# A change to a kernel

A Trainium2 kernel in raw Bass for eight cores. Each change is traced through the code before it is run; then its result is given, and at the end why.

## The inputs

From the reference program:

~~~python
kernel_name = 'mk_prb_d1_jaxref_2048_1448e3'
def setup_inputs(seed: int = 0):
    np.random.seed(seed)
    _w = jnp.asarray
    def _L0_attn_setup():
        import jax, jax.numpy as jnp
        import numpy as np
        B, T, D, S = (8, 4096, 2048, 64)
        key = jax.random.key(seed)
        ks = jax.random.split(key, 7)
        sd_in = 1.0 / np.sqrt(D)
        sd_s = 1.0 / np.sqrt(S)
        x = jax.random.normal(ks[0], (B, T, D), jnp.float32)
        Wa = jax.random.uniform(ks[1], (S, D), jnp.float32, -sd_in, sd_in)
        ba = jax.random.uniform(ks[2], (S,), jnp.float32, -sd_in, sd_in)
        Wb = jax.random.uniform(ks[3], (S, D), jnp.float32, -sd_in, sd_in)
        bb = jax.random.uniform(ks[4], (S,), jnp.float32, -sd_in, sd_in)
        Wout = jax.random.uniform(ks[5], (D, S), jnp.float32, -sd_s, sd_s)
        bout = jax.random.uniform(ks[6], (D,), jnp.float32, -sd_s, sd_s)
        return {'x': x, 'Wa': Wa, 'ba': ba, 'Wb': Wb, 'bb': bb, 'Wout': Wout, 'bout': bout}
    _L0_attn_in = _L0_attn_setup()
    def _L0_ffn_setup():
        import jax, jax.numpy as jnp
        import numpy as np
        B, S, D_IN, D_OUT = (4, 2048, 2048, 2048)
        EPS = 1e-10
        key = jax.random.key(seed)
        kx, kw, kb = jax.random.split(key, 3)
        x = jax.random.normal(kx, (B, S, D_IN), dtype=jnp.float32)
        weight = jax.random.normal(kw, (D_OUT, D_IN), dtype=jnp.float32) * 0.02
        bias = jax.random.normal(kb, (D_OUT,), dtype=jnp.float32) * 0.02
        return {'x': x, 'weight': weight, 'bias': bias}
    _L0_ffn_in = _L0_ffn_setup()
    _d = {
        "L0_attn_x": _L0_attn_in["x"],
        "L0_attn_Wa": _L0_attn_in["Wa"],
        "L0_attn_ba": _L0_attn_in["ba"],
        "L0_attn_Wb": _L0_attn_in["Wb"],
        "L0_attn_bb": _L0_attn_in["bb"],
        "L0_attn_Wout": _L0_attn_in["Wout"],
        "L0_attn_bout": _L0_attn_in["bout"],
        "L0_ffn_weight": _L0_ffn_in["weight"],
        "L0_ffn_bias": _L0_ffn_in["bias"],
    }
    _x0 = _d["L0_attn_x"]
    _d["L0_attn_x"] = jax.random.normal(jax.random.fold_in(jax.random.key(seed), 1), (8, 4096, 2048), dtype=_x0.dtype)
    del _x0
    return _d
~~~

## The kernel

This version passes the check below.

~~~python
import numpy as np
from contextlib import ExitStack
import concourse.bass as bass
import concourse.mybir as mybir
from concourse.bass_utils import run_bass_kernel_spmd
F32 = mybir.dt.float32
BF16 = mybir.dt.bfloat16
F16 = mybir.dt.float16
I32 = mybir.dt.int32
I16 = mybir.dt.int16
AF = mybir.ActivationFunctionType
OP = mybir.AluOpType
AX = mybir.AxisListType
T, D, S = 4096, 2048, 64
TT = 128
NT = T // TT
NCH = D // 128
NQ = 4
QW = D // NQ
NBANK = 6
NP = NT // 2
HD = D // 2
HC = NCH // 2
NSX = 6
MAGIC = 0x5F3759DF
INV_WN = 1.0 / (D * D)
EPS_W = 1e-10
EPS_LN = 1e-5
ABS_ACT = [c for c in range(NCH - 1) if c % 2 == 0]
ABS_DVE = [c for c in range(NCH - 1) if c % 2 == 1]
N_AA = len(ABS_ACT) + 2
N_AD = len(ABS_DVE) + 2
RND_DVE = [0, 4, 8, 12, 15]
RND_ACT = [c for c in range(NCH) if c not in RND_DVE]
PLAIN = ([(1, 2)] + [(0, q) for q in range(NQ)] + [(1, 0), (1, 1), (1, 3)]
         + [(2, q) for q in range(NQ)] + [(3, 2), (3, 3), (3, 0), (3, 1)])
NPL = len(PLAIN)
NFIRST = 7
PBANK = [6] + [i % NBANK for i in range(NPL - 1)]
SLOTS = [("X", "A11", "B11", None, 0, 0), ("Z", "A12", "B21", "ha0", 0, 0),
         ("X", "S2", "T2", None, 1, 0), ("Y", "S3", "T3", None, 1, 1),
         ("X", "S1", "T1", "hb1", 1, 1), ("Y", "A22", "T4", "hb0", 1, 0),
         ("X", "S4", "B22", "hd", 0, 1)]
NSL = 2 * len(SLOTS)
def unit_no(p, k):
    return NPL + NSL * (p - 2) + k + 1
def last_use(t):
    if t < 4:
        return 1 + max(i for i, (tt, _) in enumerate(PLAIN) if tt == t)
    return unit_no(t // 2, 3 if t % 2 == 0 else 11)
ORD = list(range(6)) + [t for n in range(3, NP) for t in (2 * n + 1, 2 * n)]
POS = {t: i for i, t in enumerate(ORD)}
TURNED = 6
def build():
    nc = bass.Bass("TRN2", target_bir_lowering=False)
    x_d = nc.dram_tensor("x", [T, D], F32, kind="ExternalInput").ap()
    wt_d = nc.dram_tensor("wt", [D, D], F32, kind="ExternalInput").ap()
    wab_d = nc.dram_tensor("wab", [128, NCH * 128], F32, kind="ExternalInput").ap()
    bab_d = nc.dram_tensor("bab", [128, 1], F32, kind="ExternalInput").ap()
    wo_d = nc.dram_tensor("wo", [S, D], F32, kind="ExternalInput").ap()
    bo_d = nc.dram_tensor("bo", [1, D], F32, kind="ExternalInput").ap()
    bi_d = nc.dram_tensor("bi", [1, D], F32, kind="ExternalInput").ap()
    idn_d = nc.dram_tensor("idn", [128, 128], F16, kind="ExternalInput").ap()
    y_d = nc.dram_tensor("y", [T, D], F32, kind="ExternalOutput").ap()
    with ExitStack() as est:
        e = est.enter_context
        def sb(name, shape, dt):
            return e(nc.sbuf_tensor(name, shape, dt))
        def sem(name):
            return e(nc.semaphore(name))
        wbuf = sb("wbuf", [128, NCH * D], F32)
        wab = sb("wab_s", [128, NCH * 128], BF16)
        wocv = sb("wocv", [65, D], BF16)
        sx = sb("sx", [128, NSX * D], F32)
        xnT = sb("xnT", [128, 4 * D], F16)
        hA = sb("hA", [65, 4 * TT], BF16)
        hD = sb("hD", [128, 2 * TT], BF16)
        sa = sb("sa", [64, 2 * TT], F32)
        sb0 = sb("sb0", [64, 2 * TT], F32)
        hs = sb("hs", [64, 2 * TT], F32)
        h_in = sb("h_in", [64, 1], F32)
        bab = sb("bab_s", [128, 1], F32)
        sidn = sb("sidn", [128, 128], F16)
        ones = sb("ones", [128, 128], F32)
        acc = sb("acc", [128, N_AA + N_AD], F32)
        tot = sb("tot", [128, 1], F32)
        scl = sb("scl", [128, 1], F32)
        inv = sb("inv", [128, 1], F32)
        ninv = sb("ninv", [128, 1], F32)
        bst = sb("bst", [128, 2 * 24], F32)
        mv = sb("mv", [128, 4 * 2], F32)
        msq = sb("msq", [128, 2], F32)
        uu = sb("uu", [128, 2], F32)
        yr = sb("yr", [128, 4], F32)
        p1r = sb("p1r", [128, 4], F32)
        nmr = sb("nmr", [128, 4], F32)
        magic = sb("magic", [128, 2], I32)
        two_i = sb("two_i", [128, 2], I32)
        shi = sb("shi", [128, 2], I32)
        pu = e(nc.psum_tensor("pu", [128, NBANK * QW], F32))
        pt = e(nc.psum_tensor("pt", [128, QW], F32))
        pab = e(nc.psum_tensor("pab", [128, 512], F32))
        s_x = [sem(f"s_x{i}") for i in range(NSX)]
        s_st = [sem(f"s_st{i}") for i in range(NSX)]
        s_w = [sem(f"s_w{c}") for c in range(NCH)]
        s_wl = sem("s_wl")
        s_idn = sem("s_idn")
        s_bab = sem("s_bab")
        s_bo = sem("s_bo")
        s_bi = sem("s_bi")
        s_wabl = sem("s_wabl")
        s_wol = sem("s_wol")
        s_wo2 = sem("s_wo2")
        s_brow = sem("s_brow")
        s_ms = sem("s_ms")
        s_aa = sem("s_aa")
        s_ad = sem("s_ad")
        s_sum = sem("s_sum")
        s_inv = sem("s_inv")
        s_hrow = sem("s_hrow")
        s_rnd = sem("s_rnd")
        s_rnv = sem("s_rnv")
        s_tern = sem("s_tern")
        s_T = sem("s_T")
        s_S = sem("s_S")
        s_mv = sem("s_mv")
        s_stats = sem("s_stats")
        s_xnb = sem("s_xnb")
        s_tr = sem("s_tr")
        s_xnT = sem("s_xnT")
        s_dt = sem("s_dt")
        s_ab = sem("s_ab")
        s_tanh = sem("s_tanh")
        s_scan = sem("s_scan")
        s_hsb = sem("s_hsb")
        s_unit = sem("s_unit")
        s_ev = sem("s_ev")
        s_v = sem("s_v")
        block = e(nc.Block())
        ptr = pt[:, :].bitcast(F16)
        def wslot(c):
            return wbuf[:, c * D:(c + 1) * D]
        wh = wbuf[:, :].bitcast(F16)
        def wpart(c, lo, hi):
            return wh[:, 2 * D * c + lo:2 * D * c + hi]
        def wpair(c, lo, hi):
            return wh[:, 2 * D * c:2 * D * (c + 2)].rearrange(
                "p (c w) -> p c w", c=2)[:, :, lo:hi]
        wint = xnT[:, 3 * D:4 * D].bitcast(I16)
        wo2 = wpart(5, HD, D).bitcast(BF16)
        xnb = wpair(6, HD, D)
        def xs(t, lo=0, hi=D):
            return sx[:, (t % NSX) * D + lo:(t % NSX) * D + hi]
        def xT(t, lo=0, hi=D):
            return xnT[:, (t % 4) * D + lo:(t % 4) * D + hi]
        def bank(b):
            if b == NBANK:
                return pt[:, :]
            return pu[:, b * QW:(b + 1) * QW]
        def sfac(n, i):
            c = {1: 0, 2: 1, 3: 2, 4: 3 + n % 2}[i]
            return wpart(c, HD, D)
        def left(p, name, c):
            if name == "A11":
                return xT(2 * p, 128 * c, 128 * (c + 1))
            if name == "A12":
                return xT(2 * p, HD + 128 * c, HD + 128 * (c + 1))
            if name == "A22":
                return xT(2 * p + 1, HD + 128 * c, HD + 128 * (c + 1))
            return sfac(p, int(name[1]))[:, 128 * c:128 * (c + 1)]
        def right(name, c, h):
            slot, lo = {"B11": (0, 0), "B21": (HC, 0), "B22": (HC, HD),
                        "T1": (0, D), "T2": (0, D + HD),
                        "T3": (HC, D), "T4": (HC, D + HD)}[name]
            return wpart(slot + c, lo + h * QW, lo + (h + 1) * QW)
        def slot_bank(p, k):
            x0, z0 = (0, 4) if p % 2 == 0 else (4, 0)
            return {"X": x0, "Y": 2, "Z": z0}[SLOTS[k // 2][0]] + k % 2
        def target(p, k):
            _, _, _, _, tile, half = SLOTS[k // 2]
            return 2 * p + tile, half * HD + (k % 2) * QW
        @block.sync
        def _(sync):
            def load(t):
                if t >= NSX:
                    sync.wait_ge(s_st[t % NSX], 32 * (t // NSX))
                sync.dma_start(out=xs(t), in_=x_d[TT * t:TT * (t + 1), :]
                               ).then_inc(s_x[t % NSX], 16)
            def store(t, lo, hi, evicted, inc=16):
                sync.wait_ge(s_ev, evicted)
                sync.dma_start(out=y_d[TT * t:TT * (t + 1), lo:hi], in_=xs(t, lo, hi)
                               ).then_inc(s_st[t % NSX], 16)
            def turn(t):
                sync.wait_ge(s_xnb, POS[t] + 1)
                sync.wait_ge(s_unit, last_use(t - 4))
                for half in range(2):
                    sync.dma_start_transpose(
                        out=xT(t, half * HD, (half + 1) * HD).rearrange(
                            "p (c w) -> p c w", c=HC),
                        in_=xnb[:, half, :]).then_inc(s_dt, 16)
            load(0)
            load(1)
            for c in range(NCH - 1):
                sync.dma_start(out=wslot(c),
                               in_=wt_d[128 * c:128 * (c + 1), :]
                               ).then_inc(s_w[c], 16)
            c = NCH - 1
            sync.dma_start(out=wbuf[:, c * D:c * D + HD],
                           in_=wt_d[128 * c:128 * (c + 1), 0:HD]).then_inc(s_w[c], 16)
            sync.dma_start(out=wbuf[:, c * D + HD:(c + 1) * D],
                           in_=wt_d[128 * c:128 * (c + 1), HD:D]).then_inc(s_wl, 16)
            load(2)
            load(3)
            sync.wait_ge(s_brow, 1)
            load(4)
            load(5)
            for t in range(4):
                store(t, 0, HD, last_use(t))
                store(t, HD, D, last_use(t))
                if t == 1:
                    load(7)
                    load(6)
            turn(7)
            for p in range(2, NP):
                n, m = p + 1, p + 2
                a, b = 2 * p, 2 * p + 1
                if m < NP:
                    load(2 * m + 1)
                if n < NP:
                    turn(2 * n)
                if m < NP:
                    load(2 * m)
                store(a, 0, HD, unit_no(p, 3))
                store(b, HD, D, unit_no(p, 9))
                if m < NP:
                    turn(2 * m + 1)
                store(b, 0, HD, unit_no(p, 11))
                if p + 1 < NP:
                    store(a, HD, D, unit_no(p, 13))
                else:
                    store(a, HD, HD + QW, unit_no(p, 12))
                    store(a, HD + QW, D, unit_no(p, 13))
            for i in range(NSX):
                tiles = len(range(i, NT, NSX))
                more = 16 if i == (NT - 2) % NSX else 0
                sync.wait_ge(s_st[i], 32 * tiles + more)
        @block.scalar
        def _(scalar):
            scalar.dma_start(out=sidn[:, :], in_=idn_d[:, :]).then_inc(s_idn, 16)
            scalar.dma_start(out=bab[:, :], in_=bab_d[:, :]).then_inc(s_bab, 16)
            scalar.dma_start(out=xs(4)[64:65, :], in_=bo_d[:, :]).then_inc(s_bo, 16)
            scalar.dma_start(out=xs(5)[64:65, :], in_=bi_d[:, :]).then_inc(s_bi, 16)
            def norm(t):
                scalar.wait_ge(s_stats, POS[t] + 1 if t >= TURNED or t in (2, 3) else
                               t // 2 * 2 + 2)
                if t == 3:
                    scalar.wait_ge(s_tern, NCH + 1)
                elif 4 <= t < TURNED:
                    scalar.wait_ge(s_unit, last_use(t - 4))
                i = t % 4
                if t < TURNED:
                    scalar.activation(xT(t), xs(t), AF.Identity, bias=nmr[:, i:i + 1],
                                      scale=yr[:, i:i + 1]).then_inc(s_xnb, 1)
                    return
                if POS[t] == TURNED:
                    scalar.wait_ge(s_T, 8)
                    scalar.wait_ge(s_unit, 14)
                else:
                    scalar.wait_ge(s_dt, 32 * (POS[t] - TURNED))
                two = xs(t).rearrange("p (h w) -> p h w", h=2)
                scalar.activation(xnb, two, AF.Identity, bias=nmr[:, i:i + 1],
                                  scale=yr[:, i:i + 1]).then_inc(s_xnb, 1)
            def resid(t):
                scalar.wait_ge(s_xnb, POS[t] + 1)
                i = t % 4
                scalar.activation(xs(t), xs(t), AF.Identity, bias=nmr[:, i:i + 1],
                                  scale=p1r[:, i:i + 1]).then_inc(s_v, 1)
            def evict_T(t, half):
                scalar.wait_ge(s_tr, 2 * POS[t] + half + 1)
                scalar.copy(xT(t, half * HD, (half + 1) * HD), ptr
                            ).then_inc(s_xnT, 1)
            def gates(n):
                scalar.wait_ge(s_ab, n + 1)
                if n >= 1:
                    scalar.wait_ge(s_scan, n)
                scalar.activation(sa[:, :], pab[0:64, 0:2 * TT], AF.Tanh,
                                  bias=bab[0:64, :])
                scalar.activation(sb0[:, :], pab[64:128, 0:2 * TT], AF.Tanh,
                                  bias=bab[64:128, :]).then_inc(s_tanh, 1)
            def states(n):
                scalar.wait_ge(s_scan, n + 1)
                if n >= 2:
                    scalar.wait_ge(s_unit, 8 * (n - 1) if n < 4 else
                                   unit_no(n - 2, NSL - 1))
                i = n % 2
                if n >= 2:
                    scalar.activation(hD[0:64, i * TT:(i + 1) * TT], hs[:, 0:TT],
                                      AF.Identity, bias=0.0, scale=inv[0:64, :])
                    scalar.activation(hD[64:128, i * TT:(i + 1) * TT], hs[:, TT:2 * TT],
                                      AF.Identity, bias=0.0, scale=ninv[0:64, :])
                scalar.activation(hA[0:64, 2 * i * TT:2 * (i + 1) * TT], hs[:, :],
                                  AF.Identity, bias=0.0, scale=inv[0:64, :]
                                  ).then_inc(s_hsb, 1)
            def absum(c, i, lo, hi):
                scalar.wait_ge(s_w[c], 16)
                if hi > HD and lo > 0:
                    scalar.wait_ge(s_wl, 16)
                if i >= 1:
                    scalar.wait_ge(s_aa, i)
                scalar.activation(pu[:, 0:hi - lo],
                                  wbuf[:, c * D + lo:c * D + hi], AF.Abs,
                                  accum_out=acc[:, i:i + 1]).then_inc(s_aa, 1)
            absum(0, 0, 0, D)
            norm(0)
            norm(1)
            absum(2, 1, 0, D)
            evict_T(0, 0)
            evict_T(0, 1)
            evict_T(1, 0)
            evict_T(1, 1)
            for i, c in enumerate(ABS_ACT):
                if i >= 2:
                    absum(c, i, 0, D)
                if i == 3:
                    resid(0)
                    resid(1)
            absum(NCH - 1, N_AA - 2, 0, QW)
            absum(NCH - 1, N_AA - 1, HD, HD + QW)
            scalar.wait_ge(s_inv, 1)
            scalar.wait_ge(s_bab, 16)
            for i, c in enumerate(RND_ACT):
                scalar.activation(wslot(c).bitcast(I16)[:, 0:D], wslot(c), AF.Identity,
                                  bias=0.0, scale=inv[:, :]).then_inc(s_rnd, 1)
                if i == 7:
                    gates(0)
            states(0)
            for n in range(1, NP):
                a, b = 2 * n, 2 * n + 1
                if n < TURNED // 2:
                    norm(a)
                    evict_T(a, 0)
                    norm(b)
                    evict_T(a, 1)
                    resid(a)
                    evict_T(b, 0)
                    evict_T(b, 1)
                    if n == 2:
                        norm(7)
                    resid(b)
                else:
                    norm(a)
                    resid(a)
                gates(n)
                states(n)
                if 4 <= n + 1 < NP:
                    norm(b + 2)
                if 3 <= n + 1 < NP:
                    resid(b + 2)
        @block.vector
        def _(vector):
            vector.memset(ones[:, :], 1.0)
            vector.memset(h_in[:, :], 0.0).then_inc(s_ms, 1)
            def stats(t):
                vector.wait_ge(s_x[t % NSX], 16 * (t // NSX + 1))
                lo = (t % 2) * 24
                for q in range(4):
                    vector.bn_stats(bst[:, lo + 6 * q:lo + 6 * q + 6],
                                    xs(t, 512 * q, 512 * (q + 1)))
                vector.drain()
                i = 2 * (t % 4)
                vector.bn_aggr(mv[:, i:i + 2], bst[:, lo:lo + 24]).then_inc(s_mv, 1)
            def scan(n):
                vector.wait_ge(s_tanh, n + 1)
                if n >= 1:
                    vector.wait_ge(s_hsb, n)
                vector.tensor_tensor_scan(hs[:, :], sa[:, :], sb0[:, :], h_in[:, 0:1],
                                          OP.mult, OP.add).then_inc(s_scan, 1)
                vector.drain()
                vector.tensor_copy(h_in[:, 0:1], hs[:, 2 * TT - 1:2 * TT])
            def add_to(out, b):
                vector.scalar_tensor_tensor(out, bank(b), scl[:, :], out,
                                            OP.mult, OP.add).then_inc(s_ev, 1)
            def plain(u):
                t, q = PLAIN[u]
                vector.wait_ge(s_v, POS[t] + 1)
                vector.wait_ge(s_unit, u + 1)
                add_to(xs(t, q * QW, (q + 1) * QW), PBANK[u])
            def take(p, k):
                t, lo = target(p, k)
                vector.wait_ge(s_v, POS[t] + 1)
                before = [j for j in range(k) if target(p, j) == (t, lo)]
                if before:
                    vector.wait_ge(s_ev, unit_no(p, before[-1]))
                vector.wait_ge(s_unit, unit_no(p, k))
                add_to(xs(t, lo, lo + QW), slot_bank(p, k))
            def absum(c, i, lo, hi):
                vector.wait_ge(s_w[c], 16)
                if hi > HD and lo > QW:
                    vector.wait_ge(s_wl, 16)
                vector.tensor_reduce(acc[:, N_AA + i:N_AA + i + 1],
                                     wbuf[:, c * D + lo:c * D + hi], axis=AX.X,
                                     op=OP.add, apply_absolute_value=True
                                     ).then_inc(s_ad, 1)
            def ternary(c):
                of = wint if c in RND_DVE else wslot(c).bitcast(I16)[:, 0:D]
                if c in RND_DVE:
                    vector.wait_ge(s_rnv, RND_DVE.index(c) + 2)
                else:
                    vector.wait_ge(s_rnd, RND_ACT.index(c) + 1)
                vector.tensor_scalar(wpart(c, 0, D), of, -1.0, 1.0,
                                     OP.max, OP.min).then_inc(s_tern, 1)
            def rounded(c):
                vector.wait_ge(s_tern, RND_DVE[RND_DVE.index(c) - 1] + 2)
                vector.tensor_scalar(wint, wslot(c), inv[:, :], None,
                                     OP.mult).then_inc(s_rnv, 1)
            def t1(c):
                vector.tensor_tensor(wpair(c, D, D + HD), wpair(c, HD, D),
                                     wpair(c, 0, HD), OP.subtract).then_inc(s_T, 1)
            def t3(c):
                vector.tensor_tensor(wpair(HC + c, D, D + HD), wpair(HC + c, HD, D),
                                     wpair(c, HD, D), OP.subtract).then_inc(s_T, 1)
            def t2(c):
                vector.tensor_tensor(wpair(c, D + HD, 2 * D), wpair(HC + c, D, D + HD),
                                     wpair(c, 0, HD), OP.add).then_inc(s_T, 1)
            def t4(c):
                vector.tensor_tensor(wpair(HC + c, D + HD, 2 * D), wpair(HC + c, 0, HD),
                                     wpair(c, D + HD, 2 * D), OP.subtract
                                     ).then_inc(s_T, 1)
            def s13(n):
                a, b = 2 * n, 2 * n + 1
                if n < TURNED // 2:
                    vector.wait_ge(s_xnT, 4 * n + 4)
                else:
                    vector.wait_ge(s_dt, 32 * (2 * n + 2 - TURNED))
                vector.tensor_tensor(sfac(n, 1), xT(b, 0, HD), xT(b, HD, D), OP.add
                                     ).then_inc(s_S, 1)
                vector.tensor_tensor(sfac(n, 3), xT(a, 0, HD), xT(b, 0, HD), OP.subtract
                                     ).then_inc(s_S, 1)
            def s2(n):
                vector.wait_ge(s_S, 4 * (n - 2) + 2)
                vector.tensor_tensor(sfac(n, 2), sfac(n, 1), xT(2 * n, 0, HD),
                                     OP.subtract).then_inc(s_S, 1)
            def s4(n):
                vector.wait_ge(s_S, 4 * (n - 2) + 3)
                vector.tensor_tensor(sfac(n, 4), xT(2 * n, HD, D), sfac(n, 2),
                                     OP.subtract).then_inc(s_S, 1)
            stats(0)
            stats(1)
            vector.wait_ge(s_bo, 16)
            vector.wait_ge(s_bi, 16)
            vector.tensor_tensor(wocv[64:65, :], xs(4)[64:65, :], xs(5)[64:65, :],
                                 OP.add).then_inc(s_brow, 1)
            for i, c in enumerate(ABS_DVE):
                absum(c, i, 0, D)
            absum(NCH - 1, N_AD - 2, QW, HD)
            absum(NCH - 1, N_AD - 1, HD + QW, D)
            vector.wait_ge(s_sum, 1)
            vector.reduce_sum(tot[:, :], pab[:, 256:256 + N_AA + N_AD], axis=AX.X)
            vector.drain()
            vector.tensor_scalar(scl[:, :], tot[:, :], INV_WN, EPS_W, OP.mult, OP.add)
            vector.drain()
            vector.reciprocal(inv[:, :], scl[:, :]).then_inc(s_inv, 1)
            vector.drain()
            for i, lo in enumerate((0, HD)):
                vector.tensor_scalar(wint[:, lo:lo + HD], wslot(0)[:, lo:lo + HD],
                                     inv[:, :], None, OP.mult).then_inc(s_rnv, 1)
                vector.wait_ge(s_rnv, i + 1)
                vector.tensor_scalar(wpart(0, lo, lo + HD), wint[:, lo:lo + HD],
                                     -1.0, 1.0, OP.max, OP.min).then_inc(s_tern, 1)
            for c in range(NCH):
                if c > 0:
                    ternary(c)
                if c == 5:
                    stats(2)
                elif c == 8:
                    stats(3)
                elif c == 13:
                    scan(0)
                elif c == 9:
                    vector.tensor_scalar(ninv[:, :], inv[:, :], -1.0, None, OP.mult
                                         ).then_inc(s_inv, 1)
                if c + 2 in RND_DVE:
                    rounded(c + 2)
            stats(4)
            stats(5)
            for u in range(NFIRST):
                plain(u)
            plain(7)
            for c in range(0, HC, 2):
                t1(c)
            scan(1)
            t3(0)
            t3(2)
            plain(8)
            plain(9)
            stats(ORD[6])
            t3(4)
            t3(6)
            plain(10)
            stats(ORD[7])
            plain(11)
            vector.wait_ge(s_T, 8)
            t2(0)
            t2(2)
            plain(12)
            plain(13)
            t2(4)
            t2(6)
            plain(14)
            s13(2)
            s2(2)
            s4(2)
            plain(15)
            scan(2)
            for p in range(2, NP):
                n, m = p + 1, p + 2
                take(p, 0)
                take(p, 1)
                if p == 2:
                    vector.wait_ge(s_T, 12)
                    t4(0)
                    t4(2)
                take(p, 2)
                take(p, 3)
                if p == 2:
                    t4(4)
                    t4(6)
                take(p, 4)
                take(p, 5)
                if m < NP:
                    stats(2 * m + 1)
                take(p, 6)
                take(p, 7)
                if m < NP:
                    stats(2 * m)
                take(p, 8)
                if n < NP:
                    scan(n)
                take(p, 9)
                if n < NP:
                    s13(n)
                take(p, 10)
                if n < NP:
                    s2(n)
                take(p, 11)
                if n < NP:
                    s4(n)
                take(p, 12)
                take(p, 13)
        @block.tensor
        def _(tensor):
            used = {}
            def turn(t, half):
                if half == 0:
                    tensor.wait_ge(s_xnb, POS[t] + 1)
                if POS[t] > 0 or half > 0:
                    tensor.wait_ge(s_xnT, 2 * POS[t] + half)
                if t == 2 and half == 0:
                    tensor.wait_ge(s_ev, 1)
                for c in range(8):
                    lo = half * HD + 128 * c
                    ins = tensor.transpose(ptr[:, 128 * c:128 * (c + 1)],
                                           xT(t, lo, lo + 128), sidn[:, :])
                ins.then_inc(s_tr, 1)
            def gate(n):
                if n < TURNED // 2:
                    tensor.wait_ge(s_xnT, 4 * n + 4)
                else:
                    tensor.wait_ge(s_dt, 32 * (2 * n + 2 - TURNED))
                if n >= 1:
                    tensor.wait_ge(s_tanh, n)
                two = xnT[:, (2 * n % 4) * D:(2 * n % 4 + 2) * D].rearrange(
                    "p (t w) -> p t w", t=2)
                for c in range(NCH):
                    ins = tensor.matmul(pab[:, 0:2 * TT], wab[:, 128 * c:128 * (c + 1)],
                                        two[:, :, 128 * c:128 * (c + 1)],
                                        start=(c == 0), stop=(c == NCH - 1))
                ins.then_inc(s_ab, 1)
            def plain_part(u, lo, hi):
                t, q = PLAIN[u]
                b = PBANK[u]
                if lo == 0:
                    if b in used:
                        tensor.wait_ge(s_ev, used[b])
                    used[b] = u + 1
                for c in range(lo, hi):
                    tensor.matmul(bank(b), xT(t, 128 * c, 128 * (c + 1)),
                                  wpart(c, q * QW, (q + 1) * QW), start=(c == 0),
                                  stop=False)
            def plain_mix(u):
                t, q = PLAIN[u]
                tensor.wait_ge(s_hsb, t // 2 + 1)
                tensor.matmul(bank(PBANK[u]), hA[:, (t % 4) * TT:(t % 4 + 1) * TT],
                              wocv[:, q * QW:(q + 1) * QW], start=False, stop=True
                              ).then_inc(s_unit, 1)
            def plain(u):
                plain_part(u, 0, NCH)
                plain_mix(u)
            def slot(p, k):
                _, lname, rname, state, _, _ = SLOTS[k // 2]
                b = slot_bank(p, k)
                h = k % 2
                tensor.wait_ge(s_ev, used[b])
                used[b] = unit_no(p, k)
                if p == 2 and rname[0] == "T":
                    tensor.wait_ge(s_T, {"1": 4, "3": 8, "2": 12, "4": 16}[rname[1]])
                if lname[0] == "S":
                    tensor.wait_ge(s_S, 4 * (p - 2) + {"1": 1, "3": 2, "2": 3, "4": 4
                                                       }[lname[1]])
                fresh = lname in ("A11", "A12", "S3")
                for c in range(HC):
                    ins = tensor.matmul(bank(b), left(p, lname, c), right(rname, c, h),
                                        start=(fresh and c == 0),
                                        stop=(state is None and c == HC - 1),
                                        skip_group_check=not fresh)
                i = p % 2
                if state is not None:
                    tensor.wait_ge(s_hsb, p + 1)
                if state == "ha0":
                    ins = tensor.matmul(bank(b), hA[:, 2 * i * TT:(2 * i + 1) * TT],
                                        wocv[:, h * QW:(h + 1) * QW],
                                        start=False, stop=True,
                                        skip_group_check=not fresh)
                elif state == "hb0":
                    ins = tensor.matmul(bank(b), hA[:, (2 * i + 1) * TT:2 * (i + 1) * TT],
                                        wocv[:, h * QW:(h + 1) * QW],
                                        start=False, stop=True,
                                        skip_group_check=not fresh)
                elif state == "hb1":
                    ins = tensor.matmul(bank(b), hA[:, (2 * i + 1) * TT:2 * (i + 1) * TT],
                                        wocv[:, HD + h * QW:HD + (h + 1) * QW],
                                        start=False, stop=True,
                                        skip_group_check=not fresh)
                elif state == "hd":
                    if p == 2:
                        tensor.wait_ge(s_wo2, 32)
                    ins = tensor.matmul(bank(b), hD[:, i * TT:(i + 1) * TT],
                                        wo2[:, h * QW:(h + 1) * QW],
                                        start=False, stop=True,
                                        skip_group_check=not fresh)
                ins.then_inc(s_unit, 1)
            tensor.wait_ge(s_idn, 16)
            turn(0, 0)
            turn(0, 1)
            turn(1, 0)
            turn(1, 1)
            def busy(n):
                for _ in range(n):
                    tensor.matmul(bank(5), xnT[:, 0:128], xnT[:, 0:QW], start=True,
                                  stop=True)
            tensor.wait_ge(s_ms, 1)
            tensor.wait_ge(s_xnT, 4)
            tensor.wait_ge(s_w[NCH - 2], 16)
            busy(5)
            tensor.wait_ge(s_w[NCH - 1], 16)
            busy(4)
            tensor.wait_ge(s_wl, 16)
            busy(2)
            tensor.wait_ge(s_aa, N_AA)
            tensor.wait_ge(s_ad, N_AD)
            tensor.matmul(pab[:, 256:256 + N_AA + N_AD], ones[:, :], acc[:, :],
                          start=True, stop=True).then_inc(s_sum, 1)
            busy(6)
            for c in range(NCH):
                if c == 0:
                    tensor.wait_ge(s_tern, 1)
                    for u in (1, 2, 5, 6):
                        plain_part(u, 0, 1)
                    tensor.wait_ge(s_tern, 2)
                    for u in (3, 4, 0):
                        plain_part(u, 0, 1)
                else:
                    tensor.wait_ge(s_tern, c + 2)
                    for u in range(NFIRST):
                        plain_part(u, c, c + 1)
                if c == 6:
                    tensor.wait_ge(s_wabl, 16)
                    gate(0)
            tensor.wait_ge(s_brow, 1)
            tensor.wait_ge(s_hrow, 1)
            tensor.wait_ge(s_wol, 16)
            for u in range(NFIRST):
                plain_mix(u)
            turn(2, 0)
            plain_part(7, 0, HC)
            turn(2, 1)
            plain_part(7, HC, NCH)
            plain_mix(7)
            turn(3, 0)
            plain_part(8, 0, HC)
            turn(3, 1)
            plain_part(8, HC, NCH)
            gate(1)
            plain_part(9, 0, NCH)
            plain_mix(8)
            plain_mix(9)
            plain(10)
            turn(4, 0)
            plain(11)
            turn(4, 1)
            plain(12)
            turn(5, 0)
            plain(13)
            turn(5, 1)
            plain(14)
            gate(2)
            plain(15)
            for p in range(2, NP):
                n = p + 1
                for k in range(NSL):
                    slot(p, k)
                    if n < NP and k == 6:
                        gate(n)
        @block.gpsimd
        def _(g):
            g.memset(magic[:, :], MAGIC)
            g.memset(two_i[:, :], 2)
            def chain(first, last):
                k = last - first + 1
                i = first % 4
                both = mv[:, 2 * i:2 * (i + k)].rearrange("p (t s) -> p s t", s=2)
                r = yr[:, i:i + k]
                u, m, h = uu[:, 0:k], msq[:, 0:k], shi[:, 0:k]
                g.wait_ge(s_mv, POS[last] + 1)
                if last >= 4:
                    g.wait_ge(s_xnb, POS[last - 4] + 1)
                    g.wait_ge(s_v, POS[last - 4] + 1)
                g.drain()
                g.tensor_scalar(u, both[:, 1, :], EPS_LN, None, OP.add)
                g.drain()
                g.tensor_tensor(h, u.bitcast(I32), two_i[:, 0:k], OP.divide)
                g.tensor_scalar(u, u, -0.5, None, OP.mult)
                g.drain()
                g.tensor_tensor(r.bitcast(I32), magic[:, 0:k], h, OP.subtract)
                for _i in range(3):
                    for c in range(k):
                        g.drain()
                        g.tensor_scalar(m[:, c:c + 1], r[:, c:c + 1], r[:, c:c + 1], u[:, c:c + 1],
                                        OP.mult, OP.mult)
                        g.drain()
                        g.tensor_scalar(r[:, c:c + 1], m[:, c:c + 1], 1.5, r[:, c:c + 1], OP.add, OP.mult)
                g.drain()
                g.tensor_tensor(nmr[:, i:i + k], both[:, 0, :], r, OP.mult)
                g.tensor_scalar(p1r[:, i:i + k], r, 1.0, None, OP.add)
                g.drain()
                g.tensor_scalar(nmr[:, i:i + k], nmr[:, i:i + k], -1.0, None, OP.mult)
                g.drain().then_inc(s_stats, k)
            chain(0, 1)
            g.wait_ge(s_wl, 16)
            g.dma_start(out=wab[:, :], in_=wab_d[:, :]).then_inc(s_wabl, 16)
            g.dma_start(out=wocv[0:64, :], in_=wo_d[:, :]).then_inc(s_wol, 16)
            g.wait_ge(s_inv, 1)
            for i in range(4):
                g.tensor_scalar(hA[64:65, i * TT:(i + 1) * TT], ones[64:65, :],
                                inv[64:65, :], None, OP.mult)
            g.drain().then_inc(s_hrow, 1)
            chain(2, 2)
            chain(3, 3)
            chain(4, 5)
            for t in ORD[TURNED:TURNED + 2]:
                chain(t, t)
            g.wait_ge(s_unit, 14)
            g.wait_ge(s_T, 8)
            g.dma_start(out=wo2[0:64, :], in_=wo_d[:, HD:D]).then_inc(s_wo2, 16)
            g.dma_start(out=wo2[64:128, :], in_=wo_d[:, HD:D]).then_inc(s_wo2, 16)
            for t in ORD[TURNED + 2:]:
                chain(t, t)
    return nc
_CACHE = {}
def kernel(L0_attn_x, L0_attn_Wa, L0_attn_ba, L0_attn_Wb, L0_attn_bb,
           L0_attn_Wout, L0_attn_bout, L0_ffn_weight, L0_ffn_bias):
    f32 = np.float32
    x = np.ascontiguousarray(np.asarray(L0_attn_x, dtype=f32))
    wab = np.concatenate([np.asarray(L0_attn_Wa, dtype=f32),
                          np.asarray(L0_attn_Wb, dtype=f32)], axis=0)
    wab = np.ascontiguousarray(wab.reshape(128, NCH, 128).transpose(2, 1, 0)
                               ).reshape(128, NCH * 128)
    bab = np.concatenate([np.asarray(L0_attn_ba, dtype=f32),
                          np.asarray(L0_attn_bb, dtype=f32)]).reshape(128, 1)
    wo = np.ascontiguousarray(np.asarray(L0_attn_Wout, dtype=f32).T)
    bo = np.asarray(L0_attn_bout, dtype=f32).reshape(1, D)
    wt = np.ascontiguousarray(np.asarray(L0_ffn_weight, dtype=f32).T)
    bi = np.asarray(L0_ffn_bias, dtype=f32).reshape(1, D)
    if "nc" not in _CACHE:
        _CACHE["nc"] = build()
    nc = _CACHE["nc"]
    idn = np.eye(128, dtype=f32).astype(np.float16)
    shared = dict(wab=wab, bab=bab, wo=wo, bo=bo, bi=bi, wt=wt, idn=idn)
    in_maps = [dict(shared, x=np.ascontiguousarray(x[b])) for b in range(8)]
    res = run_bass_kernel_spmd(nc, in_maps, core_ids=list(range(8)))
    out = np.stack([np.asarray(res.results[b]["y"]) for b in range(8)], axis=0)
    return out.astype(np.float32, copy=False)
~~~

## The check

Each version is built for the chip and then run in the instruction-level simulator with its race detector on. The run must end, and the outputs must be finite and agree with the reference within bounds. A version can fail by a data race, a semaphore race, a deadlock, NaN or inf, wrong values, a read of memory that it has not written, or a refusal by the build. The simulator fills memory that was never written with NaN and refuses most reads of bytes that still belong to an earlier tile.

## Change 1, to the kernel above

~~~diff
--- before.py
+++ after.py
@@ -48,7 +48,7 @@
     if t < 4:
         return 1 + max(i for i, (tt, _) in enumerate(PLAIN) if tt == t)
     return unit_no(t // 2, 3 if t % 2 == 0 else 11)
-ORD = list(range(6)) + [t for n in range(3, NP) for t in (2 * n + 1, 2 * n)]
+ORD = list(range(8)) + [t for n in range(4, NP) for t in (2 * n + 1, 2 * n)]
 POS = {t: i for i, t in enumerate(ORD)}
 TURNED = 6
 def build():
@@ -218,8 +218,10 @@
                 store(t, 0, HD, last_use(t))
                 store(t, HD, D, last_use(t))
                 if t == 1:
+                    load(6)
                     load(7)
-                    load(6)
+                if t == 2:
+                    turn(6)
             turn(7)
             for p in range(2, NP):
                 n, m = p + 1, p + 2
@@ -345,7 +347,7 @@
                     evict_T(b, 0)
                     evict_T(b, 1)
                     if n == 2:
-                        norm(7)
+                        norm(6)
                     resid(b)
                 else:
                     norm(a)
@@ -729,21 +731,24 @@
                 g.tensor_scalar(u, both[:, 1, :], EPS_LN, None, OP.add)
                 g.drain()
                 g.tensor_tensor(h, u.bitcast(I32), two_i[:, 0:k], OP.divide)
-                g.tensor_scalar(u, u, -0.5, None, OP.mult)
                 g.drain()
                 g.tensor_tensor(r.bitcast(I32), magic[:, 0:k], h, OP.subtract)
+                g.tensor_scalar(u, u, -0.5, None, OP.mult)
+                cols = [slice(c, c + 1) for c in range(k)]
                 for _i in range(3):
-                    for c in range(k):
-                        g.drain()
-                        g.tensor_scalar(m[:, c:c + 1], r[:, c:c + 1], r[:, c:c + 1], u[:, c:c + 1],
+                    g.drain()
+                    for c in cols:
+                        g.tensor_scalar(m[:, c], r[:, c], r[:, c], u[:, c],
                                         OP.mult, OP.mult)
-                        g.drain()
-                        g.tensor_scalar(r[:, c:c + 1], m[:, c:c + 1], 1.5, r[:, c:c + 1], OP.add, OP.mult)
+                    g.drain()
+                    for c in cols:
+                        g.tensor_scalar(r[:, c], m[:, c], 1.5, r[:, c],
+                                        OP.add, OP.mult)
                 g.drain()
-                g.tensor_tensor(nmr[:, i:i + k], both[:, 0, :], r, OP.mult)
+                for c in cols:
+                    g.tensor_scalar(nmr[:, i + c.start:i + c.stop], both[:, 0, c], -1.0,
+                                    r[:, c], OP.mult, OP.mult)
                 g.tensor_scalar(p1r[:, i:i + k], r, 1.0, None, OP.add)
-                g.drain()
-                g.tensor_scalar(nmr[:, i:i + k], nmr[:, i:i + k], -1.0, None, OP.mult)
                 g.drain().then_inc(s_stats, k)
             chain(0, 1)
             g.wait_ge(s_wl, 16)
~~~

### Trace

1. The hunks in order.
 - `ORD` becomes `list(range(8))` followed by odd-first pairs from n = 4. `POS[6]` goes from 7 to 6 and `POS[7]` from 6 to 7.
 - Sync: after the stores of tile 1, `load(6)` comes before `load(7)`. After the stores of tile 2, `turn(6)` is added (s_xnb, s_unit, s_dt, xnb, slot 2 of xnT).
 - Scalar: at n == 2, `norm(7)` becomes `norm(6)` (xnb, s_xnb, yr and nmr column 2).
 - GpSimd `chain`: the `-0.5` scaling moves behind the subtract, drains are shared by the columns, and nmr is made by one two-operation instruction per column (uu, msq, yr, nmr, p1r).

2. The new order. ORD = 0,1,2,3,4,5,6,7,9,8,11,10,... so `POS[9]` = 8 and `POS[8]` = 9, as before. `TURNED` = 6 still names the first tile turned by DMA, now tile 6. Users of ORD by index follow: Vector calls `stats(ORD[6])` = stats(6) and `stats(ORD[7])` = stats(7). GpSimd runs chain(6,6), then chain(7,7). Users that name tiles literally need checking one by one: sync's turns and scalar's norms and resids.

3. Loads and stats for tiles 6 and 7. `load(6)` waits `s_st[0]` >= 32, which the two stores of tile 0 supply. `load(7)` waits `s_st[1]` >= 32, supplied by the stores of tile 1. Both are issued before the added `turn(6)`. stats(6) waits `s_x[0]` >= 32 and stats(7) `s_x[1]` >= 32. The mv columns they overwrite belonged to tiles 2 and 3. Vector has by then passed `plain(9)`, which needs s_v >= 3, that is resid(2), which scalar issues after norm(2) and norm(3). Both of those waited for their chain's s_stats. Closed.

4. The chain arithmetic. Is there an undrained dependence among the Pool instructions? h is read from u, then `g.drain()`, then r = magic - h and u = -0.5u, on different buffers. Each pass begins with a drain, writes m for all columns, drains, and writes r for all columns; columns are disjoint. After the loop one drain precedes the nmr and p1r instructions, which only read r and both. The last `g.drain().then_inc(s_stats, k)` covers them. `both[:, 0, c]` with c a slice is [128, 1]; nmr = (mean * -1.0) * r equals the former two-step value. The operands are SBUF fp32 with an immediate and a [P, 1] scalar, the mix already used for `1.5, r`. No PSUM is touched, so the Trainium skill's ban on GpSimd access to PSUM is not met. Closed.

5. Chain waits. chain(6,6): last - 4 = 2, so s_xnb >= 3 and s_v >= 3. chain(7,7): s_xnb >= 4 and s_v >= 4. s_mv wants 7 and 8, which stats(6) and stats(7) give in that order. s_stats reaches 7 after chain(6) and 8 after chain(7). Closed.

6. norm(6) at scalar's n = 2. It waits `s_stats` >= 7. Since `POS[6] == TURNED`, it waits s_T >= 8 and s_unit >= 14. Unit 14 is `plain(13)`, which tensor issues before `turn(5, 1)`. Scalar has just passed `evict_T(b, 1)` for b = 5, so unit 14 is reachable. norm(6) writes xnb and raises s_xnb. Counting every increment so far: norm(0), norm(1), norm(2), norm(3), norm(4), norm(5), norm(6) make 7. `norm` is the only function that increments s_xnb.

7. The added `turn(6)` on sync. It waits s_xnb >= 7, met by step 6, and s_unit >= last_use(2). The tile 2 entries in PLAIN are indices 8 to 11, so last_use(2) = 12. Gate(1), the other reader of tiles 2 and 3, is issued by tensor before units 9 and 10, whose increments sit on later matmuls, so slot 2 is free. The transposes raise s_dt to 32. This part closes.

8. Who writes tile 7 into xnb now? Scalar's remaining norm calls are `norm(a)` in the else branch, a = 6 at n = 3, and `norm(b + 2)` guarded by `4 <= n + 1`. That guard first holds at n = 3, b + 2 = 9. The only call for tile 7 was the one replaced. So norm(7) is never issued, and norm(6) would be issued twice.

9. What scalar meets next. After norm(6) at n = 2 come resid(5), gates(2) and states(2). The guard `4 <= n + 1` is false with n + 1 = 3. The guard `if 3 <= n + 1 < NP: resid(b + 2)` is true, so resid(7) is issued. It does `scalar.wait_ge(s_xnb, POS[t] + 1)` with POS[7] = 7, so it wants 8. s_xnb is 7. Could another engine supply the eighth increment? Only `norm` on scalar increments it, and the next norm is scalar's own norm(6) at n = 3, behind this wait. In the version before, POS[7] was 6 and the wait was for 7, given by norm(7).

10. Do gates(2) and states(2) reach that point? Gate(2) on tensor waits s_xnT >= 12, given by the evictions of tiles 4 and 5, and s_tanh >= 2 from gates(1). scan(2) waits s_tanh >= 3. states(2) waits s_scan >= 3 and s_unit >= 8 * (2 - 1) = 8. All are supplied. Scalar therefore parks at resid(7).

11. The other engines. Sync stores tile 3 once s_ev is 16, then `turn(7)` waits s_xnb >= 8: parked. Load(9) lies behind it. Tensor at p = 2, after k = 6, runs `gate(3)`, waiting s_dt >= 32 * (8 - 6) = 64, while s_dt stands at 32: parked. Vector runs at most to `stats(9)` or the take of an unissued slot and parks as well. GpSimd's chain(9,9) waits for s_mv >= 9, which stats(9) cannot give. Nothing can move.

12. A second fault behind it. The sync loop at p = 2 still has `turn(2 * n)` = turn(6), so tile 6's slot would be turned twice and s_dt counted once too often. With norm(6) repeated and norm(7) absent, xT(7) would hold the wrong tile. The parked wait comes first, so these are never reached.

13. Weighing. The pool rewrite, the loads, the stats order and the first turn(6) all close. The scalar wait in resid(7) for s_xnb >= 8 with only seven prior increments, the eighth lying behind it on the same queue, holds on every schedule. No race earlier in the run was found. The forecast is a hang during the n = 2 pass of scalar.

Verdict before the run: it deadlocks (chance of passing: 2 in 100).

### Result

The version deadlocked.

~~~text
DeadlockException: Deadlock detected!
simulate(): machine quiescent with 5 timeline(s) still parked — deadlock:
  Core 0: ACT waits for an instruction of its own.
  Core 0: ACT is stuck at I-490 (EventSemaphore, just before kernel.py:278): s_xnb (Sem150) is 7 and must be >= 8. ACT I-495 (Activation, kernel.py:273) would add 1, but comes 5 instructions after this wait, on the same engine; 24 more instructions would add to it.
  Core 0: DVE is stuck at I-976 (EventSemaphore, just before kernel.py:369): s_x3 (Sem103) is 16 and must be >= 32. SP I-99 (DMACopy, kernel.py:187) would add 16, but comes 5 instructions after I-94, where SP is stuck; 3 more instructions would add to it.
  Core 0: PE is stuck at I-2538 (EventSemaphore, just before kernel.py:577): s_dt (Sem153) is 32 and must be >= 64. SP I-96 (DmaTransposeAnt, kernel.py:197) would add 16, but comes 2 instructions after I-94, where SP is stuck; 51 more instructions would add to it.
  Core 0: SP is stuck at I-94 (EventSemaphore, just before kernel.py:197): s_xnb (Sem150) is 7 and must be >= 8. ACT I-495 (Activation, kernel.py:273) would add 1, but comes 5 instructions after I-490, where ACT is stuck; 24 more instructions would add to it.
  Core 0: PL is stuck at I-4990 (EventSemaphore, just after kernel.py:770): s_mv (Sem148) is 8 and must be >= 9. DVE I-982 (BNStatsAggregate, kernel.py:373) would add 1, but comes 6 instructions after I-976, where DVE is stuck; 23 more instructions would add to it.
~~~

## Why change 1 failed

Another version passed the same check. Against the failing version (the hunks that bear on the fault; 7 others are left out):

~~~diff
--- before.py
+++ after.py
@@ -224,19 +226,18 @@
                     turn(6)
             turn(7)
             for p in range(2, NP):
-                n, m = p + 1, p + 2
+                m = p + 2
                 a, b = 2 * p, 2 * p + 1
                 if m < NP:
                     load(2 * m + 1)
-                if n < NP:
-                    turn(2 * n)
-                if m < NP:
                     load(2 * m)
                 store(a, 0, HD, unit_no(p, 3))
                 store(b, HD, D, unit_no(p, 9))
                 if m < NP:
                     turn(2 * m + 1)
                 store(b, 0, HD, unit_no(p, 11))
+                if m < NP:
+                    turn(2 * m)
                 if p + 1 < NP:
                     store(a, HD, D, unit_no(p, 13))
                 else:
@@ -349,14 +351,18 @@
                     if n == 2:
                         norm(6)
                     resid(b)
-                else:
+                elif n > 3:
                     norm(a)
                     resid(a)
                 gates(n)
+                if n == 2:
+                    norm(7)
                 states(n)
-                if 4 <= n + 1 < NP:
+                if n == 2:
+                    resid(6)
+                    resid(7)
+                elif 3 <= n < NP - 1:
                     norm(b + 2)
-                if 3 <= n + 1 < NP:
                     resid(b + 2)
         @block.vector
         def _(vector):
~~~

In the scalar program, `norm(7)` at `n == 2` became `norm(6)`, and no other call norms tile 7. At the end of that same pass the guard `if 3 <= n + 1 < NP:` still issues `resid(b + 2)`, which is `resid(7)`. With the new `ORD`, `POS[7]` is 7, so its `scalar.wait_ge(s_xnb, POS[t] + 1)` wants 8. Only `norm` adds to `s_xnb`, one per call, and norm(0) to norm(6) give 7. The next increment is `norm(6)` at n = 3, on the same queue behind the wait: the message's ACT I-495, five instructions after I-490. The deciding rule is in the code, and the message confirms it: an in-order engine waits for its own later instruction.

SP parks in `turn(7)` on the same count. `load(9)` is behind it, so DVE parks in `stats(9)` and Pool in `chain(9, 9)`. PE parks in `gate(3)`, with `s_dt` at 32 of 64.

The repair issues `norm(7)` at n = 2, before `resid(6)` and `resid(7)`, and `elif n > 3:` drops the second `norm(6)`. The sync loop now has `turn(2 * m)`, just before its last stores of tile a, in place of `turn(2 * n)`, so tile 6 is not turned twice. This cures the cause. A chip would hang too: the Trainium skill's page on debugging hangs lists unsatisfiable semaphore waits among the causes.

The trace in hindsight. Steps 8 and 9 decided it: the only call for tile 7 was replaced, and `resid(7)` wants 8 where seven norms give 7. Step 11 named each other engine's parking place as the message has it: `turn(7)`, `gate(3)` at 32 of 64, and `chain(9,9)` at 8 of 9; for Vector it left two places open, and the result settles `stats(9)`. Step 12's second fault, tile 6 normed and turned twice, was not run; the passing version lacks it, since `elif n > 3:` skips `norm(6)` at n = 3 and `turn(2 * m)` starts at tile 8. The Pool rewrite closed in step 4 has no part in the parked waits.

To carry over. When the processing order of two tiles is swapped, list for each tile every literal or loop-derived call in every engine's program, and check that each appears once and that the increment for a recomputed position is issued before the wait on the same queue.
